# Pairwise kernel-weighted embedding products feeding a three-layer network

A Trainium2 kernel in raw Bass, and a series of changes to it. Each change is traced through the code, then its result is given.

The batch is handled in two halves of 512 rows, and each half walks 136 units that cover 256 chunks of field pairs. The pool queue gathers embedding rows into `raw`; the scalar and vector engines split rows and kernel groups into high and low parts, with some low parts of the kernel made on the pool engine, and the tensor engine transposes the rows through `prep_ps`. For each unit the tensor engine forms bilinear products in `t_ps`, the vector engine multiplies them by `q`, and selector matmuls sum them into `z_ps`, which the scalar engine copies to `zt`. After the units, three top layers reuse the four banks of `t_ps`. Counting semaphores, several starting at `CREDIT`, order all engines and the rings `kraw`, `raw` and `prod`.

## The inputs

The reference program's inputs, by name, type and shape:

~~~text
dense_ctx: float32 [1024, 16]
ids: int32 [1024, 32]
tbl_0: float32 [12500, 64]
tbl_1: float32 [1000, 64]
tbl_2: float32 [1250, 64]
tbl_3: float32 [12500, 64]
tbl_4: float32 [1250, 64]
tbl_5: float32 [1250, 64]
tbl_6: float32 [125000, 64]
tbl_7: float32 [1250, 64]
tbl_8: float32 [1250, 64]
tbl_9: float32 [1250, 64]
tbl_10: float32 [1250, 64]
tbl_11: float32 [1250, 64]
tbl_12: float32 [1250, 64]
tbl_13: float32 [125000, 64]
tbl_14: float32 [12500, 64]
tbl_15: float32 [1250, 64]
tbl_16: float32 [125000, 64]
tbl_17: float32 [1250, 64]
tbl_18: float32 [1250, 64]
tbl_19: float32 [1000, 64]
tbl_20: float32 [12500, 64]
tbl_21: float32 [12500, 64]
tbl_22: float32 [12500, 64]
tbl_23: float32 [1000, 64]
tbl_24: float32 [1250, 64]
tbl_25: float32 [1250, 64]
tbl_26: float32 [12500, 64]
tbl_27: float32 [1000, 64]
tbl_28: float32 [1000, 64]
tbl_29: float32 [1000, 64]
tbl_30: float32 [1250, 64]
tbl_31: float32 [1250, 64]
W_top1: float32 [512, 512]
b_top1: float32 [512]
W_top2: float32 [512, 256]
b_top2: float32 [256]
W_top3: float32 [256, 1]
L0_rec_kernel: float32 [64, 496, 64]
~~~

## The kernel

This version passes the check below.

~~~python
import concourse.bass as bass
from concourse import mybir
from contextlib import ExitStack
BATCH, FIELDS, EMBED, DENSE = 1024, 32, 64, 16
H1, H2 = 512, 256
P = 128
HALVES = 2
HB = BATCH // HALVES
BT = HB // P
PACKS = FIELDS // 2
GC = 4
CHUNKS = PACKS * PACKS
GROUPS = CHUNKS // GC
TILE_CHUNKS = P // 2
ZT = CHUNKS // TILE_CHUNKS
KRING = 4
RAW = 8
SPLIT_LEAD = 5
X_LEAD = 3
Q_LEAD = 2
PRING = 4
POOL_FROM = 20
POOL_SLOTS = (0, 1, 3)
CREDIT = 1
def chunk_of(k, i):
    return k * k + i
def z_slot(c):
    return c // TILE_CHUNKS, c % 4, (c // 4) % 16
UNITS = [(k, tuple(i for i in (m, m + 1) if i <= 2 * k)) for k in range(PACKS) for m in range(0, 2 * k + 1, 2)]
NU = len(UNITS)
FIRST_UNIT = [min(u for u, (k, _) in enumerate(UNITS) if k == kk) for kk in range(PACKS)]
UNIT_OF_CHUNK = {chunk_of(k, i): u for u, (k, ii) in enumerate(UNITS) for i in ii}
def groups_due(u):
    def reach(v):
        return min(GROUPS, chunk_of(UNITS[v][0], UNITS[v][1][0]) // GC + 3)
    return range(reach(u - 1) if u else 0, reach(u))
def packs_due(u, lead):
    return [k for k in range(PACKS) if u == max(0, FIRST_UNIT[k] - lead)]
def on_pool(g):
    return g >= POOL_FROM and g % KRING in POOL_SLOTS
def lo_count(g):
    return sum(on_pool(x) == on_pool(g) for x in range(g + 1))
LO_PER_HALF = {p: sum(on_pool(g) == p for g in range(GROUPS)) for p in (False, True)}
def seen(h, per_half, v):
    if isinstance(h, int):
        return max(0, h * per_half + v)
    return h * per_half + v if v >= 0 else h * (per_half + v)
def build(nc, ids, tables, kchunks, dense, w1, b1, w2, b2, w3, sel, sel_last, ident, fold, y):
    fp32, f32r, i32 = mybir.dt.float32, mybir.dt.float32r, mybir.dt.int32
    ALU, ACT = mybir.AluOpType, mybir.ActivationFunctionType
    ctx = ExitStack()
    with ctx:
        def sb(name, shape, dt=fp32):
            return ctx.enter_context(nc.sbuf_tensor(name, shape, dt))
        def sem(name):
            return ctx.enter_context(nc.semaphore(name))
        ids_sb = sb("ids_sb", [P, BATCH // P, FIELDS], i32)
        ident_sb = sb("ident_sb", [P, P])
        fold_sb = sb("fold_sb", [P, 3 * EMBED])
        fold_r = sb("fold_r", [P, 3 * EMBED], f32r)
        ident_r = sb("ident_r", [P, P], f32r)
        sel_sb = sb("sel_sb", [P, 62])
        sel_last_sb = sb("sel_last_sb", [P, PACKS, 32])
        w1_sb = sb("w1_sb", [P, ZT, H1])
        w2_sb = sb("w2_sb", [P, H1 // P, H2])
        w3_sb = sb("w3_sb", [P, H2 // P])
        b1_sb = sb("b1_sb", [P, H1 // P])
        b2_sb = sb("b2_sb", [P, H2 // P])
        raw = sb("raw", [P, RAW, BT, 2, EMBED])
        parts = sb("parts", [P, BT, 2, 2, EMBED], f32r)
        xhl = sb("xhl", [P, FIELDS, HB], f32r)
        q = sb("q", [P, PACKS, HB])
        kraw = sb("kraw", [P, KRING, GC * P])
        khi = sb("khi", [P, KRING, GC * P], f32r)
        klo = sb("klo", [P, KRING, GC * P], f32r)
        prod = sb("prod", [P, PRING, 2, HB])
        prod_last = sb("prod_last", [P, 2, HB])
        zt = sb("zt", [P, ZT, HB])
        h1 = sb("h1", [P, H1 // P, HB])
        h2 = sb("h2", [P, H2 // P, HB])
        y_sb = sb("y_sb", [1, BATCH])
        t_ps = ctx.enter_context(nc.psum_tensor("t_ps", [P, 2, 2, HB], fp32))
        prep_ps = ctx.enter_context(nc.psum_tensor("prep_ps", [P, 2, HB], fp32))
        z_ps = ctx.enter_context(nc.psum_tensor("z_ps", [P, 2, HB], fp32))
        ids_in, consts_in, weights_in = sem("ids_in"), sem("consts_in"), sem("weights_in")
        dense_in = sem("dense_in")
        kraw_in = [sem(f"kraw_in{s}") for s in range(KRING)]
        gathered = [sem(f"gathered{s}") for s in range(RAW)]
        ident_done = sem("ident_done")
        xhi_done, xlo_done = sem("xhi_done"), sem("xlo_done")
        transposed, prep_copied = sem("transposed"), sem("prep_copied")
        khi_done, klo_dve, klo_pool = sem("khi_done"), sem("klo_dve"), sem("klo_pool")
        t_done, prod_done, summed, z_copied = sem("t_done"), sem("prod_done"), sem("summed"), sem("z_copied")
        h1_done, h1_copied, h2_done, h2_copied = sem("h1_done"), sem("h1_copied"), sem("h2_done"), sem("h2_copied")
        y_done, y_copied, y_stored = sem("y_done"), sem("y_copied"), sem("y_stored")
        block = ctx.enter_context(nc.Block())
        @block.sync
        def _(sp):
            sp.dma_start(ids_sb[:], ids).then_inc(ids_in, 16)
            def load_group(h, g, slot, first_g):
                last = (first_g - 1) * KRING + slot
                pooled = on_pool(last % GROUPS)
                if first_g:
                    per_round = sum(on_pool(last + n) == pooled for n in range(KRING))
                    count = h * LO_PER_HALF[pooled] + (g - first_g) * per_round + lo_count(last)
                else:
                    count = seen(h, LO_PER_HALF[pooled], lo_count(last % GROUPS) - LO_PER_HALF[pooled])
                sp.wait_ge(klo_pool if pooled else klo_dve, CREDIT + count)
                for lane in (0, EMBED):
                    sp.dma_start(kraw[lane:lane + EMBED, slot, :],
                                 kchunks[bass.ds(g * KRING + slot, 1), :, :].rearrange("g e n -> e (g n)")
                                 ).then_inc(kraw_in[slot], 16)
            with sp.Fori(0, HALVES) as h:
                for slot in range(KRING):
                    load_group(h, 0, slot, 0)
                sp.wait_ge(summed, CREDIT + h * NU)
                for slot in range(2):
                    sp.dma_start(prod_last[0:EMBED, slot, :], dense[:, bass.ds(h * HB, HB)]).then_inc(dense_in, 16)
                for begin, end in ((1, POOL_FROM // KRING + 1), (POOL_FROM // KRING + 1, GROUPS // KRING)):
                    with sp.Fori(begin, end) as g:
                        for slot in range(KRING):
                            load_group(h, g, slot, begin)
        @block.gpsimd
        def _(pool):
            def gather(pack, n):
                h, k = divmod(pack, PACKS)
                f, t = divmod(n, BT)
                if pack >= RAW and n == 0:
                    pool.wait_ge(xlo_done, pack - RAW + 1)
                nc.gpsimd.indirect_dma_start(
                    raw[:, pack % RAW, t, f, :], None, tables[2 * k + f],
                    bass.IndirectOffsetOnAxis(ap=ids_sb[:, h * BT + t, 2 * k + f:2 * k + f + 1], axis=0),
                ).then_inc(gathered[pack % RAW], 16)
            def ahead(h, k):
                return RAW if h else min(RAW, 4 + max(0, k - 6))
            pool.sem_inc(klo_pool, CREDIT)
            pool.wait_ge(ids_in, 16)
            issued = 0
            for h in range(HALVES):
                for u in range(NU):
                    k, done = UNITS[u][0], u - FIRST_UNIT[UNITS[u][0]] + 1
                    for g in groups_due(u):
                        if on_pool(g):
                            pool.wait_ge(khi_done, h * GROUPS + g + 1)
                            nc.gpsimd.tensor_tensor(klo[:, g % KRING, :], kraw[:, g % KRING, :],
                                                    khi[:, g % KRING, :].bitcast(fp32),
                                                    ALU.subtract).then_inc(klo_pool, 1)
                    before, after = (PACKS * h + x + ahead(h, x) for x in (k - 1, k))
                    share = before + (after - before) * done / (k + 1)
                    while issued < min(int(share * 2 * BT), HALVES * PACKS * 2 * BT):
                        gather(*divmod(issued, 2 * BT))
                        issued += 1
        @block.scalar
        def _(act):
            act.sem_inc(y_copied, CREDIT)
            act.dma_start(ident_sb[:], ident).then_inc(consts_in, 16)
            act.dma_start(fold_sb[:], fold).then_inc(consts_in, 16)
            act.dma_start(sel_sb[:], sel).then_inc(consts_in, 16)
            act.dma_start(sel_last_sb[:], sel_last).then_inc(consts_in, 16)
            for dst, src in ((w1_sb, w1), (w2_sb, w2), (w3_sb, w3), (b1_sb, b1), (b2_sb, b2)):
                act.dma_start(dst[:], src).then_inc(weights_in, 16)
            act.wait_ge(consts_in, 64)
            nc.scalar.activation(ident_r[:], ident_sb[:], ACT.Copy).then_inc(ident_done, 1)
            nc.scalar.activation(fold_r[:], fold_sb[:], ACT.Copy).then_inc(ident_done, 1)
            def split_group(h, g):
                act.wait_ge(kraw_in[g % KRING], h * (32 * GROUPS // KRING) + 32 * (g // KRING + 1))
                unit = UNIT_OF_CHUNK[(g - KRING) % GROUPS * GC + GC - 1]
                used = seen(h, NU, unit + 1 - (NU if g < KRING else 0))
                if not isinstance(used, int) or used:
                    act.wait_ge(t_done, used)
                nc.scalar.activation(khi[:, g % KRING, :], kraw[:, g % KRING, :], ACT.Copy).then_inc(khi_done, 1)
            def split_pack(h, k):
                act.wait_ge(gathered[k % RAW], h * (128 * PACKS // RAW) + 128 * (k // RAW + 1))
                act.wait_ge(transposed, CREDIT + seen(h, 3 * PACKS, 3 * k - 1))
                nc.scalar.activation(parts[:, :, :, 0, :], raw[:, k % RAW], ACT.Copy).then_inc(xhi_done, 1)
            def copy_prep(h, k, j):
                act.wait_ge(transposed, CREDIT + h * (3 * PACKS) + 3 * k + j + 1)
                dst = q[:, k, :] if j == 2 else xhl[:, 2 * k + j, :]
                nc.scalar.activation(dst, prep_ps[:, (3 * k + j) % 2, :], ACT.Copy).then_inc(prep_copied, 1)
            def copy_z(h, t):
                act.wait_ge(summed, CREDIT + h * NU + UNIT_OF_CHUNK[(t + 1) * TILE_CHUNKS - 1] + 1)
                nc.scalar.activation(zt[:, t, :], z_ps[:, t % 2, :], ACT.Copy).then_inc(z_copied, 1)
            z_at = {min(NU - 1, UNIT_OF_CHUNK[(t + 1) * TILE_CHUNKS - 1] + 4): t for t in range(ZT - 1)}
            def splits_and_copies(h, u):
                for g in groups_due(u):
                    split_group(h, g)
                splits, xs, qs = (packs_due(u, lead) for lead in (SPLIT_LEAD, X_LEAD, Q_LEAD))
                for k in sorted({*splits, *xs, *qs}):
                    if k in splits:
                        split_pack(h, k)
                    if k in xs:
                        copy_prep(h, k, 0)
                        copy_prep(h, k, 1)
                    if k in qs:
                        copy_prep(h, k, 2)
            splits_and_copies(0, 0)
            with act.Fori(0, HALVES) as h:
                for u in range(NU):
                    if u:
                        splits_and_copies(h, u)
                    if u in z_at:
                        copy_z(h, z_at[u])
                copy_z(h, ZT - 1)
                with act.If(h < HALVES - 1):
                    splits_and_copies(h + 1, 0)
                act.wait_ge(weights_in, 80)
                for m in range(H1 // P):
                    act.wait_ge(h1_done, h * (H1 // P) + m + 1)
                    nc.scalar.activation(h1[:, m, :], t_ps[:, m // 2, m % 2, :], ACT.Relu,
                                         bias=b1_sb[:, m:m + 1]).then_inc(h1_copied, 1)
                for m in range(H2 // P):
                    act.wait_ge(h2_done, h * (H2 // P) + m + 1)
                    nc.scalar.activation(h2[:, m, :], t_ps[:, 0, m, :], ACT.Relu,
                                         bias=b2_sb[:, m:m + 1]).then_inc(h2_copied, 1)
                act.wait_ge(y_done, h + 1)
                nc.scalar.activation(y_sb[:, bass.ds(h * HB, HB)], t_ps[0:1, 1, 0, :], ACT.Copy).then_inc(y_copied, 1)
                act.wait_ge(y_copied, CREDIT + h + 1)
                act.dma_start(y[:, bass.ds(h * HB, HB)], y_sb[:, bass.ds(h * HB, HB)]).then_inc(y_stored, 16)
            act.wait_ge(y_stored, 16 * HALVES)
        @block.vector
        def _(dve):
            def split_pack(h, k):
                dve.wait_ge(xhi_done, h * PACKS + k + 1)
                nc.vector.tensor_tensor(parts[:, :, :, 1, :], raw[:, k % RAW], parts[:, :, :, 0, :].bitcast(fp32),
                                        ALU.subtract).then_inc(xlo_done, 1)
            def split_group(h, g):
                dve.wait_ge(khi_done, h * GROUPS + g + 1)
                nc.vector.tensor_tensor(klo[:, g % KRING, :], kraw[:, g % KRING, :],
                                        khi[:, g % KRING, :].bitcast(fp32), ALU.subtract).then_inc(klo_dve, 1)
            def multiply(h, u):
                k, chunk_is = UNITS[u]
                dve.wait_ge(t_done, h * NU + u + 1)
                if len(chunk_is) == 2:
                    dve.wait_ge(summed, CREDIT + seen(h, NU, u - PRING + 1))
                    nc.vector.tensor_tensor(prod[:, u % PRING], t_ps[:, u % 2],
                                            q[:, k:k + 1, :].broadcast_to([P, 2, HB]), ALU.mult).then_inc(prod_done, 1)
                else:
                    if k >= 2:
                        dve.wait_ge(summed, CREDIT + h * NU + FIRST_UNIT[k - 1])
                    nc.vector.tensor_tensor(prod_last[EMBED:P, k % 2, :], t_ps[EMBED:P, u % 2, 0, :],
                                            q[EMBED:P, k, :], ALU.mult).then_inc(prod_done, 1)
            def splits(h, u):
                for g in groups_due(u):
                    if not on_pool(g):
                        split_group(h, g)
                for k in packs_due(u, SPLIT_LEAD):
                    split_pack(h, k)
            dve.sem_inc(klo_dve, CREDIT)
            dve.sem_inc(prod_done, CREDIT)
            splits(0, 0)
            with dve.Fori(0, HALVES) as h:
                for u in range(NU):
                    if u:
                        splits(h, u)
                    multiply(h, u)
                with dve.If(h < HALVES - 1):
                    splits(h + 1, 0)
        @block.tensor
        def _(pe):
            def transpose_x(h, k):
                for j in range(2):
                    if 3 * k + j >= 2:
                        pe.wait_ge(prep_copied, h * (3 * PACKS) + 3 * k + j - 1)
                    if j == 0:
                        pe.wait_ge(xlo_done, h * PACKS + k + 1)
                    for t in range(BT):
                        last = nc.tensor.matmul(prep_ps[:, (3 * k + j) % 2, t * P:(t + 1) * P],
                                                parts[:, t, j, :, :], ident_r[:], start=True, stop=True)
                    last.then_inc(transposed, 1)
            def fold_q(h, k):
                pe.wait_ge(prep_copied, h * (3 * PACKS) + 3 * k + 2)
                for j in range(2):
                    last = nc.tensor.matmul(prep_ps[:, (3 * k + 2) % 2, :], fold_r[:, (1 - j) * EMBED:(1 - j) * EMBED + P],
                                            xhl[:, 2 * k + j, :], start=(j == 0), stop=(j == 1))
                last.then_inc(transposed, 1)
            def prepare(h, u):
                xs, qs = packs_due(u, X_LEAD), packs_due(u, Q_LEAD)
                for k in sorted({*xs, *qs}):
                    if k in xs:
                        transpose_x(h, k)
                    if k in qs:
                        fold_q(h, k)
            def bilinear(h, u):
                k, chunk_is = UNITS[u]
                if u == FIRST_UNIT[k]:
                    pe.wait_ge(prep_copied, h * (3 * PACKS) + 3 * k + 3)
                pe.wait_ge(prod_done, CREDIT + seen(h, NU, u - 1))
                for n, i in enumerate(chunk_is):
                    c = chunk_of(k, i)
                    g, at = divmod(c, GC)
                    if at == 0:
                        pe.wait_ge(klo_pool if on_pool(g) else klo_dve,
                                   CREDIT + h * LO_PER_HALF[on_pool(g)] + lo_count(g))
                    for part, w in enumerate((khi, klo)):
                        last = nc.tensor.matmul(t_ps[:, u % 2, n, :], w[:, g % KRING, at * P:(at + 1) * P],
                                                xhl[:, i, :], start=(part == 0), stop=(part == 1))
                last.then_inc(t_done, 1)
            def feature_sums(h, u):
                k, chunk_is = UNITS[u]
                pe.wait_ge(prod_done, CREDIT + h * NU + u + 1)
                for n, i in enumerate(chunk_is):
                    tile, group, pos = z_slot(chunk_of(k, i))
                    if chunk_of(k, i) % TILE_CHUNKS == 0 and tile >= 2:
                        pe.wait_ge(z_copied, h * ZT + tile - 1)
                    last_chunk = i == 2 * k
                    w = sel_last_sb[:, k, :] if last_chunk else sel_sb[:, 30 - 2 * pos:62 - 2 * pos]
                    src = prod_last[:, k % 2, :] if last_chunk else prod[:, u % PRING, n, :]
                    last = nc.tensor.matmul(z_ps[32 * group:32 * group + 32, tile % 2, :], w, src,
                                            start=(pos == 0), stop=(pos == 15))
                last.then_inc(summed, 1)
            pe.sem_inc(summed, CREDIT)
            pe.sem_inc(transposed, CREDIT)
            pe.wait_ge(consts_in, 64)
            pe.wait_ge(ident_done, 2)
            prepare(0, 0)
            with pe.Fori(0, HALVES) as h:
                for u in range(NU):
                    if u:
                        prepare(h, u)
                    if u == 0:
                        pe.wait_ge(dense_in, h * 32 + 32)
                    if u == 1:
                        pe.wait_ge(y_copied, CREDIT + h)
                    bilinear(h, u)
                    if u % 2 and u >= 3:
                        feature_sums(h, u - 3)
                        feature_sums(h, u - 2)
                feature_sums(h, NU - 2)
                feature_sums(h, NU - 1)
                with pe.If(h < HALVES - 1):
                    prepare(h + 1, 0)
                pe.wait_ge(weights_in, 80)
                for t in range(ZT):
                    pe.wait_ge(z_copied, h * ZT + t + 1)
                    for m in range(H1 // P):
                        last = nc.tensor.matmul(t_ps[:, m // 2, m % 2, :], w1_sb[:, t, m * P:(m + 1) * P],
                                                zt[:, t, :], start=(t == 0), stop=(t == ZT - 1))
                        if t == ZT - 1:
                            last.then_inc(h1_done, 1)
                for t in range(H1 // P):
                    pe.wait_ge(h1_copied, h * (H1 // P) + max(t + 1, H2 // P))
                    for m in range(H2 // P):
                        last = nc.tensor.matmul(t_ps[:, 0, m, :], w2_sb[:, t, m * P:(m + 1) * P],
                                                h1[:, t, :], start=(t == 0), stop=(t == H1 // P - 1))
                        if t == H1 // P - 1:
                            last.then_inc(h2_done, 1)
                for t in range(H2 // P):
                    pe.wait_ge(h2_copied, h * (H2 // P) + t + 1)
                    last = nc.tensor.matmul(t_ps[0:1, 1, 0, :], w3_sb[:, t:t + 1], h2[:, t, :],
                                            start=(t == 0), stop=(t == H2 // P - 1))
                last.then_inc(y_done, 1)
def kernel(dense_ctx, ids, W_top1, b_top1, W_top2, b_top2, W_top3, L0_rec_kernel, **tables):
    import numpy as np
    import concourse.bacc as bacc
    from concourse.bass_utils import run_bass_kernel_spmd
    k_epf = np.ascontiguousarray(np.asarray(L0_rec_kernel).transpose(2, 1, 0))
    w1 = np.asarray(W_top1)
    pairs = FIELDS * (FIELDS - 1) // 2
    kchunks = np.zeros((EMBED, CHUNKS, 2, EMBED), k_epf.dtype)
    w1_rows = np.zeros((ZT, P, H1), w1.dtype)
    sel = np.zeros((P, 62), np.float32)
    sel[:EMBED, 30] = 1
    sel[EMBED:, 31] = 1
    sel_last = np.zeros((P, PACKS, 32), np.float32)
    for k in range(PACKS):
        for i in range(2 * k + 1):
            c = chunk_of(k, i)
            tile, group, pos = z_slot(c)
            row = 32 * group + 2 * pos
            for half, j in enumerate((2 * k, 2 * k + 1)):
                if i == j:
                    w1_rows[tile, row + half] = w1[pairs + k]
                    continue
                pair = i * (2 * FIELDS - 1 - i) // 2 + (j - i - 1)
                kchunks[:, c, half] = k_epf[:, pair]
                w1_rows[tile, row + half] = w1[pair]
            if i == 2 * k:
                sel_last[k, k, 2 * pos] = 1
                sel_last[EMBED:, k, 2 * pos + 1] = 1
    fold = np.zeros((P, 3 * EMBED), np.float32)
    fold[:, EMBED:2 * EMBED] = np.tile(np.eye(EMBED, dtype=np.float32), (2, 1))
    dense = np.zeros((EMBED, BATCH), np.asarray(dense_ctx).dtype)
    dense[:DENSE] = np.asarray(dense_ctx).T
    def tiles(a):
        a = np.asarray(a)
        return np.ascontiguousarray(a.reshape(-1, P, a.shape[1]).transpose(1, 0, 2))
    arrays = {
        "ids": np.ascontiguousarray(np.asarray(ids).reshape(BATCH // P, P, FIELDS).transpose(1, 0, 2)),
        "kchunks": np.ascontiguousarray(kchunks.reshape(EMBED, GROUPS, GC * P).transpose(1, 0, 2)),
        "dense": dense,
        "w1": np.ascontiguousarray(w1_rows.transpose(1, 0, 2)),
        "b1": np.ascontiguousarray(np.asarray(b_top1).reshape(-1, P).T),
        "w2": tiles(W_top2),
        "b2": np.ascontiguousarray(np.asarray(b_top2).reshape(-1, P).T),
        "w3": np.ascontiguousarray(np.asarray(W_top3).reshape(-1, P).T),
        "sel": sel,
        "sel_last": sel_last,
        "fold": fold,
        "ident": np.eye(P, dtype=np.float32),
    }
    for f in range(FIELDS):
        arrays[f"tbl_{f}"] = np.ascontiguousarray(tables[f"tbl_{f}"])
    nc = bacc.Bacc("TRN2", target_bir_lowering=False, num_devices=1)
    aps = {n: nc.dram_tensor(n, a.shape, mybir.dt.from_np(a.dtype), kind="ExternalInput").ap()
           for n, a in arrays.items()}
    y = nc.dram_tensor("y", (1, BATCH), mybir.dt.float32, kind="ExternalOutput").ap()
    build(nc, tables=[aps.pop(f"tbl_{f}") for f in range(FIELDS)], y=y, **aps)
    r = run_bass_kernel_spmd(nc, [arrays], core_ids=[0])
    return r.results[0]["y"].reshape(BATCH, 1)
~~~

## The check

Each version is built for the chip and then run in the instruction-level simulator with its race detector on. The run must end, and the outputs must be finite and agree with the reference within bounds. A version can fail by a data race (a PSUM bank conflict among them), a semaphore race, a deadlock, NaN or inf, wrong values, a read of memory that it has not written, or a refusal by the build. The simulator fills memory that was never written with NaN and refuses most reads of bytes that still belong to an earlier tile.

## Change 1, to the kernel above

~~~diff
--- before.py
+++ after.py
@@ -330,20 +330,19 @@
                 with pe.If(h < HALVES - 1):
                     prepare(h + 1, 0)
                 pe.wait_ge(weights_in, 80)
-                for t in range(ZT):
-                    pe.wait_ge(z_copied, h * ZT + t + 1)
-                    for m in range(H1 // P):
+                pe.wait_ge(z_copied, h * ZT + ZT)
+                for m in range(H1 // P):
+                    for t in range(ZT):
                         last = nc.tensor.matmul(t_ps[:, m // 2, m % 2, :], w1_sb[:, t, m * P:(m + 1) * P],
                                                 zt[:, t, :], start=(t == 0), stop=(t == ZT - 1))
-                        if t == ZT - 1:
-                            last.then_inc(h1_done, 1)
-                for t in range(H1 // P):
-                    pe.wait_ge(h1_copied, h * (H1 // P) + max(t + 1, H2 // P))
-                    for m in range(H2 // P):
+                    last.then_inc(h1_done, 1)
+                for m in range(H2 // P):
+                    for t in range(H1 // P):
+                        if m == 0:
+                            pe.wait_ge(h1_copied, h * (H1 // P) + t + 1)
                         last = nc.tensor.matmul(t_ps[:, 0, m, :], w2_sb[:, t, m * P:(m + 1) * P],
                                                 h1[:, t, :], start=(t == 0), stop=(t == H1 // P - 1))
-                        if t == H1 // P - 1:
-                            last.then_inc(h2_done, 1)
+                    last.then_inc(h2_done, 1)
                 for t in range(H2 // P):
                     pe.wait_ge(h2_copied, h * (H2 // P) + t + 1)
                     last = nc.tensor.matmul(t_ps[0:1, 1, 0, :], w3_sb[:, t:t + 1], h2[:, t, :],
~~~

The change reorders the first two top-layer matmul loops so that each output block m runs all its t steps in turn, with one `z_copied` wait ahead of the first layer and `h1_copied` waits only at m == 0. Two things are to be checked: whether each `t_ps` bank is read out before the second layer overwrites it, and whether the m == 0 waits also cover the m == 1 matmuls.

`h1_done` rises once per m, on the t = 3 matmul of that block. The scalar engine then copies `t_ps[:, m // 2, m % 2, :]` to `h1[:, m, :]` and raises `h1_copied`. A row of 512 fp32 values fills one 2 KiB bank, so the four blocks sit in four banks. The second layer writes only banks (0, 0) and (0, 1). Its first matmul waits for `h * 4 + 1`, the copy that empties (0, 0). Bank (0, 1) is first written at m = 1, after the t = 3 wait for `h * 4 + 4`. The third layer's bank (1, 0) was emptied by the third copy, inside that same count.

The m = 1 matmuls read `h1[:, 0]` to `h1[:, 3]` and stand on the tensor queue behind all four m = 0 waits, so every tile they read is written. The single `z_copied` wait of `h * 4 + 4` can be met: `copy_z(h, ZT - 1)` precedes the scalar engine's `If` and needs only `summed` from `feature_sums(h, NU - 1)`, issued earlier. That call also waited for the last `prod_done`, so the vector engine has left `t_ps`.

Verdict: it passes the check.

Result: the version passed the check.

## Change 2, on top of change 1

~~~diff
--- before.py
+++ after.py
@@ -20,7 +20,6 @@
 Q_LEAD = 2
 PRING = 4
 POOL_FROM = 20
-POOL_SLOTS = (0, 1, 3)
 CREDIT = 1
 def chunk_of(k, i):
     return k * k + i
@@ -35,9 +34,13 @@
         return min(GROUPS, chunk_of(UNITS[v][0], UNITS[v][1][0]) // GC + 3)
     return range(reach(u - 1) if u else 0, reach(u))
 def packs_due(u, lead):
-    return [k for k in range(PACKS) if u == max(0, FIRST_UNIT[k] - lead)]
+    out = [0] if u == 0 else []
+    k = UNITS[u][0]
+    if k + 1 < PACKS and u == max(FIRST_UNIT[k], FIRST_UNIT[k + 1] - lead):
+        out.append(k + 1)
+    return out
 def on_pool(g):
-    return g >= POOL_FROM and g % KRING in POOL_SLOTS
+    return g >= POOL_FROM and g % 2 == 1
 def lo_count(g):
     return sum(on_pool(x) == on_pool(g) for x in range(g + 1))
 LO_PER_HALF = {p: sum(on_pool(g) == p for g in range(GROUPS)) for p in (False, True)}
@@ -122,33 +125,36 @@
                             load_group(h, g, slot, begin)
         @block.gpsimd
         def _(pool):
-            def gather(pack, n):
+            def gather(pack):
                 h, k = divmod(pack, PACKS)
-                f, t = divmod(n, BT)
-                if pack >= RAW and n == 0:
-                    pool.wait_ge(xlo_done, pack - RAW + 1)
-                nc.gpsimd.indirect_dma_start(
-                    raw[:, pack % RAW, t, f, :], None, tables[2 * k + f],
-                    bass.IndirectOffsetOnAxis(ap=ids_sb[:, h * BT + t, 2 * k + f:2 * k + f + 1], axis=0),
-                ).then_inc(gathered[pack % RAW], 16)
-            def ahead(h, k):
-                return RAW if h else min(RAW, 4 + max(0, k - 6))
+                if pack >= RAW:
+                    old = pack - RAW
+                    pool.wait_ge(xlo_done, old + 1)
+                for f in range(2):
+                    for t in range(BT):
+                        nc.gpsimd.indirect_dma_start(
+                            raw[:, pack % RAW, t, f, :], None, tables[2 * k + f],
+                            bass.IndirectOffsetOnAxis(ap=ids_sb[:, h * BT + t, 2 * k + f:2 * k + f + 1], axis=0),
+                        ).then_inc(gathered[pack % RAW], 16)
             pool.sem_inc(klo_pool, CREDIT)
             pool.wait_ge(ids_in, 16)
             issued = 0
             for h in range(HALVES):
                 for u in range(NU):
-                    k, done = UNITS[u][0], u - FIRST_UNIT[UNITS[u][0]] + 1
+                    k = UNITS[u][0]
+                    target = PACKS * h + (min(k + RAW, k + 3 + 2 * max(0, k - 6)) if h == 0 else k + RAW)
+                    target = min(target, HALVES * PACKS)
+                    if u == 0 and h == 0:
+                        target = 2
                     for g in groups_due(u):
                         if on_pool(g):
-                            pool.wait_ge(khi_done, h * GROUPS + g + 1)
+                            n = h * GROUPS + g
+                            pool.wait_ge(khi_done, n + 1)
                             nc.gpsimd.tensor_tensor(klo[:, g % KRING, :], kraw[:, g % KRING, :],
                                                     khi[:, g % KRING, :].bitcast(fp32),
                                                     ALU.subtract).then_inc(klo_pool, 1)
-                    before, after = (PACKS * h + x + ahead(h, x) for x in (k - 1, k))
-                    share = before + (after - before) * done / (k + 1)
-                    while issued < min(int(share * 2 * BT), HALVES * PACKS * 2 * BT):
-                        gather(*divmod(issued, 2 * BT))
+                    while issued < target:
+                        gather(issued)
                         issued += 1
         @block.scalar
         def _(act):
~~~

The change reschedules packs in `packs_due`, gives the pool engine odd groups from `POOL_FROM` on, and issues gathers by whole packs up to a target. Two things are to be checked: whether the counts in `load_group` and `bilinear` match the new `klo_pool` and `klo_dve` increments, and whether each pack's gathers are issued without a circular wait through `xlo_done` and `khi_done`.

`on_pool` now takes 21, 23 up to 63: 22 groups per half, leaving 42 to the vector engine. In rounds 1 to 5 a slot's former group is at most 19, so `per_round` is 4 and the count is `(g - 1) * 4 + slot + 1`. From round 6 `last` is 20 to 23, `lo_count` gives 21, 1, 22, 2, and `per_round` is 2, the step of each parity. Round 0 of the second half asks for 41, 21, 42, 22, the ordinals of groups 60 to 63. Both engines still add `CREDIT`, and `bilinear` uses `lo_count(g)` on the same semaphores.

Eight gathers of 16 give the 128 that `gathered` needs. The target is 2 at u = 0 and 4 at u = 1, then at least k + 3, so pack k + 1 is issued no later than pack k's first unit. It never passes k + 8: the newest pack k + 7 waits for `xlo_done` of k, the split of pack k - 1, made during earlier units. A pool group waits for `khi_done`; the scalar engine splits that group at the head of the same unit, needing `t_done` only of earlier units and a load that waits for the low split of the group that last held the slot, due in an earlier unit. Half 1 adds 16 to both sides, so no circle closes.

Verdict: it passes the check.

Result: the version passed the check.

## Change 3, on top of change 2

~~~diff
--- before.py
+++ after.py
@@ -336,19 +336,20 @@
                 with pe.If(h < HALVES - 1):
                     prepare(h + 1, 0)
                 pe.wait_ge(weights_in, 80)
-                pe.wait_ge(z_copied, h * ZT + ZT)
-                for m in range(H1 // P):
-                    for t in range(ZT):
+                for t in range(ZT):
+                    pe.wait_ge(z_copied, h * ZT + t + 1)
+                    for m in range(H1 // P):
                         last = nc.tensor.matmul(t_ps[:, m // 2, m % 2, :], w1_sb[:, t, m * P:(m + 1) * P],
                                                 zt[:, t, :], start=(t == 0), stop=(t == ZT - 1))
-                    last.then_inc(h1_done, 1)
-                for m in range(H2 // P):
-                    for t in range(H1 // P):
-                        if m == 0:
-                            pe.wait_ge(h1_copied, h * (H1 // P) + t + 1)
+                        if t == ZT - 1:
+                            last.then_inc(h1_done, 1)
+                for t in range(H1 // P):
+                    pe.wait_ge(h1_copied, h * (H1 // P) + max(t + 1, H2 // P))
+                    for m in range(H2 // P):
                         last = nc.tensor.matmul(t_ps[:, 0, m, :], w2_sb[:, t, m * P:(m + 1) * P],
                                                 h1[:, t, :], start=(t == 0), stop=(t == H1 // P - 1))
-                    last.then_inc(h2_done, 1)
+                        if t == H1 // P - 1:
+                            last.then_inc(h2_done, 1)
                 for t in range(H2 // P):
                     pe.wait_ge(h2_copied, h * (H2 // P) + t + 1)
                     last = nc.tensor.matmul(t_ps[0:1, 1, 0, :], w3_sb[:, t:t + 1], h2[:, t, :],
~~~

The change makes t the outer loop of the first two top-layer matmuls, with a `z_copied` wait per tile and an `h1_copied` wait per t step. Two things are to be checked: whether accumulation groups that are open together lie in separate `t_ps` banks, and whether the threshold `max(t + 1, H2 // P)` ensures that both second-layer output banks have been read out before they are overwritten.

With t outside, four accumulation groups are open at once, one for each m, in `t_ps[:, m // 2, m % 2, :]`. Each is 512 fp32 wide, one whole 2 KiB bank, so they are banks (0, 0), (0, 1), (1, 0) and (1, 1). The `start=(t == 0)` matmul of one group clears written bits only in its own bank (the Trainium skill, "PSUM — Partial Sum Buffer"). The second layer holds two open groups, in (0, 0) and (0, 1), again apart. Tile t of `zt` is read only after `z_copied` reaches `h * ZT + t + 1`, and all four `copy_z` calls stand before the scalar engine's waits on `h1_done`.

`h1_done` rises for m = 0 to 3 at t = 3, and the scalar copies raise `h1_copied` in that order. The thresholds for t = 0 to 3 are 2, 2, 3, 4 above `h * 4`. The first value, 2, means that blocks 0 and 1 have left (0, 0) and (0, 1) before either is restarted at t = 0. Every threshold is at least t + 1, so `h1[:, t, :]` is written. By 3, bank (1, 0) is empty too, and the third layer writes only there.

Verdict: it passes the check.

Result: the version passed the check.

## Change 4, on top of change 2

~~~diff
--- before.py
+++ after.py
@@ -165,50 +165,37 @@
             act.dma_start(sel_last_sb[:], sel_last).then_inc(consts_in, 16)
             for dst, src in ((w1_sb, w1), (w2_sb, w2), (w3_sb, w3), (b1_sb, b1), (b2_sb, b2)):
                 act.dma_start(dst[:], src).then_inc(weights_in, 16)
-            act.wait_ge(consts_in, 64)
-            nc.scalar.activation(ident_r[:], ident_sb[:], ACT.Copy).then_inc(ident_done, 1)
-            nc.scalar.activation(fold_r[:], fold_sb[:], ACT.Copy).then_inc(ident_done, 1)
             def split_group(h, g):
                 act.wait_ge(kraw_in[g % KRING], h * (32 * GROUPS // KRING) + 32 * (g // KRING + 1))
-                unit = UNIT_OF_CHUNK[(g - KRING) % GROUPS * GC + GC - 1]
-                used = seen(h, NU, unit + 1 - (NU if g < KRING else 0))
-                if not isinstance(used, int) or used:
-                    act.wait_ge(t_done, used)
+                if g >= KRING:
+                    act.wait_ge(t_done, h * NU + UNIT_OF_CHUNK[(g - KRING) * GC + GC - 1] + 1)
                 nc.scalar.activation(khi[:, g % KRING, :], kraw[:, g % KRING, :], ACT.Copy).then_inc(khi_done, 1)
             def split_pack(h, k):
                 act.wait_ge(gathered[k % RAW], h * (128 * PACKS // RAW) + 128 * (k // RAW + 1))
-                act.wait_ge(transposed, CREDIT + seen(h, 3 * PACKS, 3 * k - 1))
+                act.wait_ge(transposed, h * (3 * PACKS) + 3 * k)
                 nc.scalar.activation(parts[:, :, :, 0, :], raw[:, k % RAW], ACT.Copy).then_inc(xhi_done, 1)
-            def copy_prep(h, k, j):
-                act.wait_ge(transposed, CREDIT + h * (3 * PACKS) + 3 * k + j + 1)
-                dst = q[:, k, :] if j == 2 else xhl[:, 2 * k + j, :]
-                nc.scalar.activation(dst, prep_ps[:, (3 * k + j) % 2, :], ACT.Copy).then_inc(prep_copied, 1)
+            def copy_pack(h, k):
+                for j in range(3):
+                    act.wait_ge(transposed, h * (3 * PACKS) + 3 * k + j + 1)
+                    dst = q[:, k, :] if j == 0 else xhl[:, 2 * k + j - 1, :]
+                    nc.scalar.activation(dst, prep_ps[:, (3 * k + j) % 2, :], ACT.Copy).then_inc(prep_copied, 1)
             def copy_z(h, t):
-                act.wait_ge(summed, CREDIT + h * NU + UNIT_OF_CHUNK[(t + 1) * TILE_CHUNKS - 1] + 1)
+                act.wait_ge(summed, h * NU + UNIT_OF_CHUNK[(t + 1) * TILE_CHUNKS - 1] + 1)
                 nc.scalar.activation(zt[:, t, :], z_ps[:, t % 2, :], ACT.Copy).then_inc(z_copied, 1)
             z_at = {min(NU - 1, UNIT_OF_CHUNK[(t + 1) * TILE_CHUNKS - 1] + 4): t for t in range(ZT - 1)}
-            def splits_and_copies(h, u):
-                for g in groups_due(u):
-                    split_group(h, g)
-                splits, xs, qs = (packs_due(u, lead) for lead in (SPLIT_LEAD, X_LEAD, Q_LEAD))
-                for k in sorted({*splits, *xs, *qs}):
-                    if k in splits:
-                        split_pack(h, k)
-                    if k in xs:
-                        copy_prep(h, k, 0)
-                        copy_prep(h, k, 1)
-                    if k in qs:
-                        copy_prep(h, k, 2)
-            splits_and_copies(0, 0)
             with act.Fori(0, HALVES) as h:
                 for u in range(NU):
-                    if u:
-                        splits_and_copies(h, u)
+                    for g in groups_due(u):
+                        split_group(h, g)
+                    splits, copies = packs_due(u, 5), packs_due(u, 3)
+                    for k in sorted({*splits, *copies}):
+                        if k in splits:
+                            split_pack(h, k)
+                        if k in copies:
+                            copy_pack(h, k)
                     if u in z_at:
                         copy_z(h, z_at[u])
                 copy_z(h, ZT - 1)
-                with act.If(h < HALVES - 1):
-                    splits_and_copies(h + 1, 0)
                 act.wait_ge(weights_in, 80)
                 for m in range(H1 // P):
                     act.wait_ge(h1_done, h * (H1 // P) + m + 1)
~~~

The change rewrites the scalar engine's preparation code: it removes the two constant copies and the early next-half call, drops several count offsets, and merges the copies into `copy_pack`. Two things are to be checked: whether every wait on `ident_done` and read of `ident_r` and `fold_r` still has a producer, and whether `copy_pack` sends each `prep_ps` result to the buffer the tensor engine's order implies.

The two deleted `ACT.Copy` lines were the only writers of `ident_r` and `fold_r` and the only increments of `ident_done`. The tensor queue still runs `pe.sem_inc(transposed, CREDIT)`, waits for `consts_in` and then stands at `pe.wait_ge(ident_done, 2)` with the count at 0. `transpose_x` and `fold_q`, the only writers of `prep_ps`, are both behind that line.

`copy_pack` waits for `h * (3 * PACKS) + 3 * k + j + 1`, which is 1 for h = 0, k = 0, j = 0. The credit alone makes `transposed` 1. On the scalar queue, groups 0 to 2 are split, then `split_pack` passes with `gathered[0]` at 128 and `transposed` at least 0. `copy_pack` follows, its wait passes on the credit, and it reads `prep_ps[:, 0, :]`, which no matmul has written.

Further faults lie behind this. The tensor order is field 2k, field 2k + 1, then the fold, while `copy_pack` sends j = 0 to `q` and the rest to `xhl`. The next wait, for 2, could never be met with the tensor queue held, but the read of unwritten `prep_ps` comes one step earlier.

Verdict: it reads memory that it has not written, or goes out of bounds.

Result: the version read memory that it had not written, or went out of bounds.

~~~text
RuntimeError: Attempt to read data for psum tensor prep_ps (id: 2) accessed memory that's uninitialized
~~~
